# A change to a kernel

A Trainium2 kernel in raw Bass. Each change is traced through the code before it is run; then its result is given, and at the end why.

## The inputs

From the reference program:

~~~python
kernel_name = 'mk_gnn_resnorm_d2_gnn_r8_118ed0'
~~~

The reference program's inputs, by name, type and shape:

~~~text
x: float32 [6250, 256]
src: int32 [106250]
dst: int32 [106250]
edge_weight: float32 [106250]
edge_weight_n2: float32 [106250]
L0_gnn_gamma: float32 [256]
L0_gnn_beta: float32 [256]
L0_gnn_W_in: float32 [256, 256]
L0_gnn_b_in: float32 [256]
L0_gnn_W_out: float32 [256, 256]
L0_gnn_b_out: float32 [256]
L0_gnn_W_x2i: float32 [512, 512]
L0_gnn_b_x2i: float32 [512]
L0_gnn_W_h2h: float32 [256, 512]
L1_gnn_weight: float32 [256, 256]
L1_gnn_bias: float32 [256]
~~~

## The kernel

This version passes the check below. Parts that the changes do not touch are left out, as marked.

~~~python
import concourse.bass as bass
import concourse.mybir as mybir
from contextlib import ExitStack
P = 128
N, D, E = 6250, 256, 106250
NT = -(-N // P)
NTP = NT + 1
FULL = N // P
TAIL = N - FULL * P
CPG = 4
GE = CPG * P
NG = -(-(E // GE + NT) // 8) * 8
# ... lines 13 to 18 left out
MW = 260
MROWS = NU * UR + NG * GE - E
SPAN = 6
SPANS = FULL // SPAN
FIRST = 23
GATES = 3
RING = 4
# ... lines 26 to 43 left out
def need(engine, semaphore, value):
    if not isinstance(value, int) or value > 0:
        engine.wait_ge(semaphore, value)
def is_tile(t):
    return not isinstance(t, int) or 0 <= t < NT
def over_tiles(engine, step, after=0, lag=1, turn=2):
    peeled = -(-lag // turn)
    for t in range(turn * peeled):
        step(t, t % turn)
    with engine.Fori(peeled, FULL // turn) as i:
        for s in range(turn):
            step(turn * i + s, s)
    for t in range(FULL, FULL + 1 + after):
        step(t, t % turn)
def gnn_program(nc, x, src, dst, edge_weight, edge_weight_n2, gamma, beta, w_in, b_in, w_out, b_out,
                w_x2i, b_x2i, w_h2h, w_l1, b_l1, out):
    ctx = ExitStack()
    with ctx:
# ... lines 62 to 69 left out
        S = Semaphores()
# ... lines 71 to 77 left out
        node_a = sb("node_a", [P, NTP, D])
        node_c = sb("node_c", [P, NTP, MW])
        work = sb("work", [P, max(6 * NC + 4096, RING * CPG * MW + 4 * GE + RING * 4 * MW)])
        def area(at, shape, dt=F32):
            n = 1
            for d in shape:
                n *= d
            v = work[:, at:at + n]
            if len(shape) == 2:
                v = v.rearrange("p (a b) -> p a b", b=shape[1])
            elif len(shape) == 3:
                v = v.rearrange("p (a b c) -> p a b c", b=shape[1], c=shape[2])
            return v if dt == F32 else v.bitcast(dt)
        flat_c = node_c[:, :, :].rearrange("p t d -> p (t d)")
        def part_c(k, n=1):
            return flat_c[:, k * NC:(k + n) * NC]
        raw_si, raw_di = area(0, [NC], I32), area(NC, [NC], I32)
        raw_place = area(0, [NC])
        raw = [area((2 + k) * NC, [NC]) for k in range(4)]
# ... lines 97 to 110 left out
        w1 = sb("w1", [P, 2, D])
# ... lines 112 to 115 left out
        eps_c = sb("eps_c", [P, 1])
# ... lines 117 to 143 left out
        zeros = sb("zeros", [P, 1, MW])
        stage = sb("stage", [P, RING, CPG], I32)
        bn6, mv, rstd = sb("bn6", [P, 2, 6]), sb("mv", [P, 4, 2]), sb("rstd", [P, 4, 1])
        mv_all, rstd_all = sb("mv_all", [P, NT, 2]), sb("rstd_all", [P, NT])
        big = area(0, [RING, CPG, MW])
        hot_at = RING * CPG * MW
        hot = area(hot_at, [2, CPG, P])
        hot_b = [area(hot_at + 1024 + k * GE, [CPG, P]) for k in range(2)] + [v.rearrange("p (a b) -> p a b", b=P) for v in (bio_b, bx_b)]
        hot_w = area(hot_at + 1024, [2, CPG, P])
        tab = area(hot_at + 2048, [2, D])
        place_b = area(hot_at + 2560, [2, GE])
        extra = hot_at + 3584
        cx, cg, ct = (area(extra + a, [n]) for a, n in ((0, D), (D, 3 * D), (4 * D, D)))
        pair = area(hot_at + 2048, [RING, 4, MW])
        gates_in = columns[:, 8 * D:8 * D + GATES * 4 * D].rearrange("p (k n) -> p k n", k=GATES)
# ... lines 159 to 165 stand in the diff
        last_hot = [hot[:, k, :, :] for k in range(2)] + [area(hot_at + 2304 + k * GE, [CPG, P]) for k in range(LAST_HOTS - 2)]
        last_rows = [big[:, k, :, 0:D] for k in range(RING)] + [area(hot_at + 2304 + (LAST_HOTS - 2) * GE, [CPG, D])] + [
            columns[:, 4 * NU + k * CPG * D:4 * NU + (k + 1) * CPG * D].rearrange("p (j d) -> p j d", d=D)
            for k in range(LAST_ROWS - RING - 1)]
        xs, xt = area(6 * NC, [RING, 2 * D]), area(6 * NC + 3904, [D])
        shift_t, bio_t, w_t = area(6 * NC + 2048, [2, P]), area(6 * NC + 2304, [4, P]), area(6 * NC + 2880, [8, P])
        const_row = xs[0:1, 2:4, :]
        in_sums = node_a[:, :, :].rearrange("p t d -> p (t d)").rearrange("p (k n) -> p k n", k=2)
# ... lines 174 to 179 stand in the diff
        def halves(v):
            return v.rearrange("p (k n) -> p k n", k=2)
        def bank(name, n=1):
            return ctx.enter_context(nc.psum_tensor(name, [P, n * 2 * D], F32))
        ps, two_banks = [bank(f"ps{i}") for i in range(6)], bank("ps67", 2)
        ps += [two_banks[:, k * 2 * D:(k + 1) * 2 * D] for k in range(2)]
        picked = two_banks[:, 0:NC]
        def tile_of(table, t, d=D):
            return table[:, bass.ds(t, 1), 0:d].rearrange("p o d -> p (o d)")
        def row_view(v):
            return v.rearrange("(o n) -> o n", o=1)
        PLAIN, ALL = NG_PLAIN // RING, NG // RING
        PAIRS = NU // 2
        PAIRS_T = PAIRS // (PLAIN - FIRST)
        PACKED = NTP // 2
        LOW_BITS, WIN_BITS = 13, 6
        RANKED = 1 + (PACKED + 1) // 2
        BASES_T = 6
        LAST = NCH // CPG
        LAST_TURNS = LAST // RING
        LOADS_W = 11 * 16
        STATS = FULL // 2 + 1
        SUMMED = FULL // (2 * RING)
        SQUARED = SUMMED + 1 + FULL // 4
        SHIFTS = SQUARED + 5
# ... lines 205 to 210 stand in the diff
            sp.wait_ge(S["pads_set"], 1)
            full2 = (E - P * GE) // GE
            for a, to in ((src, raw_si), (dst, raw_di), (edge_weight, raw[2]), (edge_weight_n2, raw[3])):
                v = to.rearrange("p (h q) -> p h q", h=2)
                for s, d in ((a[0:P * GE].rearrange("(g q) -> g q", q=GE), v[:, 0, :]),
                             (a[P * GE:(P + full2) * GE].rearrange("(g q) -> g q", q=GE), v[0:full2, 1, :])):
                    sp.dma_start(d, s).then_inc(S["edges_loaded"], 16)
            sp.wait_ge(S["flagged"], 1)
            general = nc.sync.value_load(flag[0:1, 0:1], min_val=0, max_val=1)
            with sp.If(general):
                sp.wait_ge(S["re_empty"], 1)
                for g in range(NG // 16):
                    sp.dma_start(records[g * 16 * GE:(g + 1) * 16 * GE, :].rearrange("(p q) k -> p (q k)", p=P),
                                 rec[:, 0:16 * GE // P, :].rearrange("p q k -> p (q k)")).then_inc(S["re_cleared"], 16)
                sp.wait_ge(S["re_put"], 16 * NC)
# ... lines 226 to 241 left out
            sp.dma_start(xt[0:TAIL, :], x[FULL * P:N, :]).then_inc(S["xt_loaded"], 16)
# ... lines 243 to 259 left out
            def out_loads(g, s):
                need(sp, S["out_mm"], g - 1)
                r = nc.sync.value_load(low_tab[0:1, bass.ds(g, 1)], min_val=0, max_val=N - P)
# ... lines 263 to 265 left out
            def out_turn(i):
                for s in range(RING):
                    out_loads(RING * i + s, s)
                    if s == 2 and is_tile(i):
                        sp.wait_ge(S["c_h"], i + 1)
                        sp.wait_ge(S["c_turned"], i + 1)
                        if isinstance(i, int) and i + 1 == FULL:
                            sp.dma_start(cx[0:TAIL, :], x[FULL * P:N, :]).then_inc(S["cx_loaded"], 16)
                        elif is_tile(i + 1):
                            sp.dma_start(cx, x[bass.ds((i + 1) * P, P), :]).then_inc(S["cx_loaded"], 16)
                    if s == 3 and is_tile(i):
# ... lines 277 to 279 left out
            with sp.Fori(1, FULL - 1) as i:
                out_turn(i)
            for i in range(FULL - 1, PLAIN):
                out_turn(i)
            with sp.If(general):
                with sp.Fori(PLAIN, ALL) as i:
# ... lines 286 to 300 left out
            with sp.Fori(1, PAIRS // RING) as i:
                for k in range(RING):
                    back_load(RING * i + k, k)
            def gates_load(t, s):
# ... lines 305 to 307 left out
                if isinstance(t, int) and t == FULL:
                    sp.dma_start(gates_in[0:TAIL, s, 3 * D:4 * D], x[FULL * P:N, :]).then_inc(S[f"gates_load{s}"], 16)
# ... lines 310 to 313 left out
            sp.dma_start(const_b.rearrange("p k n -> p (k n)"),
                         const_rows.rearrange("(o k) n -> o (k n)", o=1).broadcast_to([P, 4 * D])).then_inc(S["const_moved"], 16)
            def x1_store(k, n=SPAN):
                sp.wait_ge(S["x1_made"], k * SPAN + n)
                sp.dma_start(x1_table[bass.ds(k * (SPAN * P), n * P), :].rearrange("(t p) d -> p t d", p=P),
                             node_c[:, bass.ds(k * SPAN, n), 0:D]).then_inc(S["x1_stored"], 16)
            for t in range(3 * SPAN):
                gates_load(t, t % GATES)
            with sp.Fori(3, SPANS) as i:
                for s in range(SPAN):
                    gates_load(SPAN * i + s, s % GATES)
                    if s == SPAN - 1:
                        x1_store(i - 3)
            gates_load(FULL, 0)
            for k in range(SPANS - 3, SPANS - 1):
                x1_store(k)
# ... lines 330 to 345 stand in the diff
            link = Chain(pool, S["constants"])
            nc.gpsimd.memset(ones[:, :], 1.0)
            link(nc.gpsimd.memset(ident[:, :], 0.0))
            link(nc.gpsimd.affine_select(out=ident[:, :], in_=ident[:, :], compare_op=ALU.not_equal, fill=1.0,
                                         base=0, pattern=[[-1, P]], channel_multiplier=1))
            link(nc.gpsimd.affine_select(out=upper[:, :], in_=ones[:, :], compare_op=ALU.is_gt, fill=0.0,
                                         base=0, pattern=[[1, P]], channel_multiplier=-1))
            nc.gpsimd.memset(zeros[:, :, :], 0.0)
            nc.gpsimd.memset(eps_c[:, :], EPS)
            nc.gpsimd.iota(iota[:, :], [[1, P]], base=0, channel_multiplier=0, allow_small_or_imprecise_dtypes=True)
            nc.gpsimd.iota(iota_u, [[UR, NU]], base=0, channel_multiplier=0, allow_small_or_imprecise_dtypes=True)
            nc.gpsimd.iota(pcol[:, :], [[0, 1]], base=0, channel_multiplier=1, allow_small_or_imprecise_dtypes=True)
            nc.gpsimd.iota(iota_w[:, :], [[1, NTP]], base=0, channel_multiplier=0,
                           allow_small_or_imprecise_dtypes=True).then_inc(S["constants"], 2)
            pool.wait_ge(S["flagged"], 1)
            general = nc.gpsimd.value_load(flag[0:1, 0:1], min_val=0, max_val=1)
            with pool.If(general):
                pool.wait_ge(S["re_cleared"], 16 * (NG // 16))
                with pool.Fori(0, NC // RING) as i:
                    pool.wait_ge(S["re_staged"], i + 1)
                    pool.sem_inc(S["may"], 1)
# ... lines 367 to 370 left out
            def gather(table, tag, lo, hi):
                with pool.Fori(lo, hi) as i:
                    for s in range(RING):
                        pool.wait_ge(S[f"{tag}_staged"], RING * i + s + 1)
                        pool.sem_inc(S["may"], 1)
# ... lines 376 to 381 left out
            pool.sem_inc(S["may"], 1)
            gather(x, "in", 0, FIRST)
            def scatter(lo, hi):
                with pool.Fori(lo, hi) as i:
                    for s in range(RING):
# ... lines 387 to 389 left out
                        pool.sem_inc(S["may"], 1)
# ... lines 391 to 395 left out
            pool.sem_inc(S["may"], 1)
# ... lines 397 to 402 left out
            def x_and_new(t, s):
                pool.wait_ge(S["gates_made"], t + 1)
                need(pool, S["e_y"], t - 1)
                pool.sem_inc(S["may"], 1)
                new = gb[:, s % 2, D:2 * D]
                nc.gpsimd.tensor_tensor(hn[:, s % 2, :], gates_in[:, s % GATES, 2 * D:3 * D], new, ALU.subtract).then_inc(S["hn_made"], 1)
                nc.gpsimd.tensor_tensor(xn[:, s % 2, :], new, gates_in[:, s % GATES, 3 * D:4 * D], ALU.add).then_inc(S["xn_made"], 1)
                y = tile_of(node_c, t)
                pool.wait_ge(S["hn_made"], t + 1)
                nc.gpsimd.tensor_tensor(y, hn[:, s % 2, :], gb[:, s % 2, 0:D], ALU.mult).then_inc(S["e_m"], 1)
                pool.wait_ge(S["xn_made"], t + 1)
                pool.wait_ge(S["e_m"], t + 1)
                pool.sem_inc(S["may"], 1)
                nc.gpsimd.tensor_tensor(y, y, xn[:, s % 2, :], ALU.add).then_inc(S["e_y"], 1)
            over_tiles(pool, x_and_new, turn=SPAN)
            pool.wait_ge(S["x1_ready"], 1)
            pool.sem_inc(S["may"], 1)
            pool.wait_ge(S["back_kept"], 2 * PAIRS)
            pool.sem_inc(S["may"], 1)
            for g in range(LAST):
                k = g % LAST_ROWS
                if g >= LAST_ROWS:
                    pool.wait_ge(S["second_mm"], g - LAST_ROWS + 1)
                    pool.sem_inc(S["may"], 1)
# ... lines 427 to 431 left out
        def _(act):
# ... lines 433 to 440 left out
            for d, s in ((wio[:, :, 0:D], w_in.rearrange("(k p) n -> p k n", p=P)),
# ... lines 442 to 444 left out
                         (w1[:, :, :], w_l1.rearrange("(k p) n -> p k n", p=P)),
# ... lines 446 to 454 left out
            def x_square(q, s, p=P, n=2):
                act.wait_ge(S["x_shifted"], q + 1)
                act.sem_inc(S["may"], 1)
                nc.scalar.activation(xs[0:p, s, 0:n * D], xs[0:p, s, 0:n * D], ACT.Square).then_inc(S["x_sq"], 1)
            def in_scale(i, s):
                act.wait_ge(S[f"in_rows{s}"], (i + 1) * 16 * CPG)
                act.sem_inc(S["may"], 1)
                for j in range(CPG):
                    last = nc.scalar.activation(big[:, s, j, 0:D], big[:, s, j, 0:D], ACT.Copy,
                                                scale=carried[:, bass.ds((RING * i + s) * CPG + j, 1), 1])
# ... lines 465 to 469 left out
            with act.Fori(0, X_SHIFT) as i:
                scale_turn(i)
            with act.Fori(X_SHIFT, X_SHIFT + XPAIRS // RING) as i:
# ... lines 473 to 475 left out
            x_square(XPAIRS, 0, TAIL, 1)
            scale_turn(X_SHIFT + XPAIRS // RING)
            act.wait_ge(S["x_var"], 1)
            nc.scalar.activation(scale_b[:, :], scale_b[:, :], ACT.Sqrt, bias=eps_c[:, :]).then_inc(S["x_var"], 1)
# ... lines 480 to 482 left out
            nc.scalar.activation(w_t[:, 0:4, :], ps[3][:, :].rearrange("p (k n) -> p k n", k=4), ACT.Copy)
            nc.scalar.activation(w_t[:, 4:8, :], ps[0][:, :].rearrange("p (k n) -> p k n", k=4), ACT.Copy).then_inc(S["prep_out"], 1)
            scale_turn(PREP + 2)
            act.wait_ge(S["prep_mm"], 2)
            nc.scalar.activation(bio_t, ps[1][:, :].rearrange("p (k n) -> p k n", k=4), ACT.Copy).then_inc(S["prep_out"], 1)
# ... lines 488 to 490 left out
            for k in range(2):
                last = nc.scalar.activation(const_row[:, k, :], ps[2 * k][0:1, :], ACT.Copy)
            last.then_inc(S["const_made"], 1)
            with act.Fori(PREP + 4, FIRST) as i:
                scale_turn(i)
            def out_turn(i, tiles):
                for s in range(RING):
# ... lines 498 to 500 left out
                    act.sem_inc(S["may"], 1)
                    for j in range(CPG):
                        b = ps[2 * (s % 2) + j // 2]
                        last = nc.scalar.activation(big[:, s, j, 0:D], b[:, (j % 2) * D:(j % 2 + 1) * D], ACT.Copy,
                                                    scale=carried[:, bass.ds(g * CPG + j, 1), 0])
                    last.then_inc(S["out_msg"], 1)
                    if s == 0 and tiles:
                        act.wait_ge(S["c_turned"], i + 1)
                        need(act, S["c_mm"], i)
                        nc.scalar.activation(ct, ps[6][:, 0:D], ACT.Copy).then_inc(S["c_out"], 1)
            act.wait_ge(S["slots_ready"], 1)
            out_turn(0, True)
            with act.Fori(1, NT) as i:
# ... lines 514 to 516 left out
            with act.If(general):
                with act.Fori(PLAIN, ALL) as i:
                    out_turn(i, False)
            def keep(q, k, n):
# ... lines 521 to 524 left out
                act.sem_inc(S["may"], 1)
                for u in range(2):
                    need(act, S["back_kept"], 2 * q + u)
                    nc.scalar.activation(back_id[:, bass.ds(to[u], 2)], pair[:, k, 2 * u:2 * u + 2, D + 3], ACT.Copy)
                    nc.scalar.activation(back[:, bass.ds(to[u], 2), :], pair[:, k, 2 * u:2 * u + 2, D + 1:D + 3],
                                         ACT.Copy).then_inc(S["back_kept"], 1)
            act.wait_ge(S["back_load0"], 16)
            act.sem_inc(S["may"], 1)
            nc.scalar.activation(back_id[:, 2 * NU - NT:2 * NU], zeros[:, 0, 0:NT], ACT.Copy)
            nc.scalar.activation(back[:, 2 * NU - NT:2 * NU, :].rearrange("p c k -> p (c k)"), zeros[:, 0, 0:2 * NT],
                                 ACT.Copy).then_inc(S["back_cleared"], 1)
            act.wait_ge(S["back_cleared"], 1)
            with act.Fori(0, PLAIN - FIRST) as i:
# ... lines 538 to 542 left out
            with act.If(general):
                with act.Fori(PLAIN, ALL) as i:
# ... lines 545 to 547 left out
            def gates_step(t, s):
                r = 1 - s
                if is_tile(t):
                    need(act, S["e_turned"], t - 1)
                    act.sem_inc(S["may"], 1)
                    nc.scalar.activation(node_rows[:, s, :], tile_of(node_c, t), ACT.Copy).then_inc(S["e_rows"], 1)
                if is_tile(t - 1):
                    need(act, S["e_mm"], t - 2)
                    nc.scalar.activation(st[:, r, 0:2, :], in_sums[:, :, bass.ds((t - 1) * P, P)], ACT.Copy)
                    act.wait_ge(S["e_turned"], t)
                    nc.scalar.activation(st[:, r, 2:4, :], halves(ps[r][:, 0:D]), ACT.Copy).then_inc(S["e_out"], 1)
                if is_tile(t - 3):
# ... lines 560 to 564 left out
                    nc.scalar.activation(in_sums[:, :, bass.ds((t - 3) * P, P)], halves(zeros[:, 0, 0:D]), ACT.Copy).then_inc(S["in_cleared"], 1)
            def deviation(k, n=SPAN):
                act.wait_ge(S["y_stats"], k + 1)
                act.sem_inc(S["may"], 1)
                nc.scalar.activation(rstd_all[:, bass.ds(k * SPAN, n)], mv_all[:, bass.ds(k * SPAN, n), 1], ACT.Sqrt,
                                     bias=eps_c[:, :]).then_inc(S["y_dev"], 1)
            for t in range(2 * SPAN):
                gates_step(t, t % 2)
            with act.Fori(2, SPANS) as i:
                for s in range(SPAN):
                    gates_step(SPAN * i + s, s % 2)
                    if s == 1:
                        deviation(i - 2)
            for t in range(FULL, FULL + 4):
                gates_step(t, t % 2)
                if t == FULL + 1:
                    deviation(SPANS - 2)
            deviation(SPANS - 1, SPAN + 1)
            def square_pair(k, s, p=P, n=2):
                act.wait_ge(S["x1_shifted"], k + 1)
                act.sem_inc(S["may"], 1)
                nc.scalar.activation(shifted[0:p, s, 0:n * D], shifted[0:p, s, 0:n * D], ACT.Square).then_inc(S["x1_sq"], 1)
            for i in range(0, FULL // 4):
                for s in range(2):
                    square_pair(2 * i + s, s)
# ... lines 590 to 608 stand in the diff
            pe.wait_ge(S["widest"], 1)
            nc.tensor.matmul(ps[6][:, 0:1], ones[:, :], widest[:, :], start=True, stop=True).then_inc(S["widest"], 1)
            def place_sums(ready, done):
                pe.wait_ge(ready, 1)
                nc.tensor.matmul(ps[6][:, 0:NTP], upper[:, :], cnt[:, :], start=True, stop=True)
                nc.tensor.matmul(ps[7][:, 0:NTP], ones[:, :], cnt[:, :], start=True, stop=True).then_inc(done, 1)
            pe.wait_ge(S["flagged"], 1)
            general = nc.tensor.value_load(flag[0:1, 0:1], min_val=0, max_val=1)
            def by_chunk(v):
                return v.rearrange("p (h j q) -> p h j q", h=2, j=CPG)
            with pe.If(general):
                for n in range(8):
                    if n:
                        pe.wait_ge(S["re_copied"], n)
                    for j in range(CPG):
                        last = nc.tensor.transpose(ps[6][:, j * P:(j + 1) * P], by_chunk(raw[n // 2])[:, n % 2, j, :], ident[:, :])
# ... lines 625 to 649 left out
            def x_sum(i, s):
                pe.wait_ge(S[f"xs_loaded{s}"], 16 * i)
                nc.tensor.matmul(ps[0][:, :], ones[:, :], xs[:, s, :], start=isinstance(i, int) and s == 0, stop=False).then_inc(S["x_used"], 1)
            def x_square_sum(i, s):
                pe.wait_ge(S["x_sq"], RING * (i - X_SHIFT) + s - 1)
                nc.tensor.matmul(ps[1][:, :], ones[:, :], xs[:, (s - 2) % RING, :], start=isinstance(i, int) and i == X_SHIFT and s == 2,
# ... lines 656 to 659 left out
            def last_square_sums(i, s):
                if s < 2:
                    x_square_sum(i, s)
                elif s == 2:
                    pe.wait_ge(S["x_sq"], XPAIRS + 1)
                    nc.tensor.matmul(ps[1][:, 0:D], ones[0:TAIL, :], xs[0:TAIL, 0, 0:D], start=False, stop=True).then_inc(S["x_sq_used"], 1)
            in_turn(0)
            in_turn(1, x_sum)
            with pe.Fori(2, 1 + XPAIRS // RING) as i:
                in_turn(i, x_sum)
            pe.wait_ge(S["xt_loaded"], 16)
            nc.tensor.matmul(ps[0][:, 0:D], ones[0:TAIL, :], xt[0:TAIL, :], start=False, stop=True).then_inc(S["x_sum"], 1)
            in_turn(X_SHIFT, first_square_sums)
            with pe.Fori(X_SHIFT + 1, X_SHIFT + XPAIRS // RING) as i:
# ... lines 674 to 753 left out
            with pe.Fori(1, NT) as i:
# ... lines 755 to 757 left out
            with pe.If(general):
                with pe.Fori(PLAIN, ALL) as i:
# ... lines 760 to 778 left out
            with pe.Fori(1, PLAIN - FIRST) as i:
                both_turn(i)
            with pe.If(general):
                with pe.Fori(PLAIN, ALL) as i:
                    in_turn(i)
            def gates_step(t, s):
                if is_tile(t):
                    pe.wait_ge(S["e_rows"], t + 1)
                    need(pe, S["e_out"], t - 1)
# ... lines 788 to 790 left out
                if is_tile(t - 1):
                    r = 1 - s
                    pe.wait_ge(S["e_out"], t)
                    need(pe, S["gate_sums"], t - 2)
                    for k in range(4):
                        last = nc.tensor.matmul(ps[2 + r][:, :], st[:, r, k, :], wx[:, k, :], start=k == 0, stop=k == 3)
                    last.then_inc(S["e_mm"], 1)
            over_tiles(pe, gates_step, 1)
            def x1_sums(i, s):
                pe.wait_ge(S["x1_made"], NT)
                t = 2 * (RING * i + s)
                nc.tensor.matmul(ps[6][:, :], ones[:, :], node_c[:, t:t + 2, 0:D], start=t == 0, stop=False)
            def last_x1_sum():
                nc.tensor.matmul(ps[6][:, 0:D], ones[0:TAIL, :], node_c[0:TAIL, FULL, 0:D], start=False, stop=True).then_inc(S["x1_sum"], 1)
# ... lines 805 to 807 left out
            def last_pair_sum(k, s):
                pe.wait_ge(S["x1_sq"], k + 1)
                nc.tensor.matmul(ps[7][:, 0:D], ones[0:TAIL, :], shifted[0:TAIL, s, 0:D], start=False, stop=True).then_inc(S["x1_sq_used"], 1)
# ... lines 811 to 828 left out
            def pairs(i, s):
                if s % 2:
                    pair_sum(2 * (i - SUMMED - 1) + s // 2, s // 2, first=isinstance(i, int) and i == SUMMED + 1 and s == 1)
            second_turn(SUMMED + 1, pairs)
            for i in range(SUMMED + 2, SQUARED):
                second_turn(i, pairs)
            second_turn(SQUARED)
            last_pair_sum(STATS - 1, 0)
            second_turn(SQUARED + 1)
            second_turn(SQUARED + 2)
            pe.wait_ge(S["d_var"], 3)
            for k in range(2):
                nc.tensor.transpose(ps[6][:, k * P:(k + 1) * P], mean_b[:, k * P:(k + 1) * P], ident[:, :])
                last = nc.tensor.transpose(ps[7][:, k * P:(k + 1) * P], scale_b[:, k * P:(k + 1) * P], ident[:, :])
            last.then_inc(S["d_turned"], 1)
            second_turn(SQUARED + 3)
            pe.wait_ge(S["w1_scaled"], 1)
            for k in range(2):
                last = nc.tensor.matmul(ps[7][:, 0:D], mean_t[:, k, :], w1[:, k, :], start=k == 0, stop=k == 1)
# ... lines 848 to 861 stand in the diff
            V = nc.vector
            V.memset(raw_si[:, GE:2 * GE], NT * P)
            V.memset(raw_di[:, GE:2 * GE], N - 1)
            V.memset(raw[2][:, GE:2 * GE], 0.0)
            V.memset(raw[3][:, GE:2 * GE], 0.0)
            link(V.memset(xs[0:1, 0, 0:1], 0.0))
            dve.sem_inc(S["pads_set"], 1)
            V.memset(node_a[:, :, :], 0.0)
            dve.wait_ge(S["edges_loaded"], 16 * 12)
            V.tensor_copy(raw[0], raw_si)
            link(V.tensor_copy(raw[1], raw_di))
            def mean_of(to, sums, n=N):
                link(V.tensor_scalar(to[:, :], sums[:, 0:D], 1.0 / n, None, ALU.mult))
                link(V.scalar_tensor_tensor(to[:, :], sums[:, D:2 * D], 1.0 / n, to[:, :], ALU.mult, ALU.add))
            def by_half(v):
# ... lines 877 to 881 left out
            link(V.tensor_tensor(wide[:, :], dhigh[:, :], dlow[:, :], ALU.subtract))
# ... lines 883 to 888 left out
            with dve.If(general):
# ... lines 890 to 911 left out
                with dve.Fori(0, NTP) as w:
# ... lines 913 to 916 left out
                    chain(V.tensor_tensor(mask, scan, mask, ALU.mult))
# ... lines 918 to 924 left out
                sub(V.tensor_tensor(starts[:, :], ends[:, :], alig[:, :], ALU.subtract))
                sub(V.scalar_tensor_tensor(basew[:, :], starts[:, :], -1.0, ps[6][:, 0:NTP], ALU.add, ALU.add))
                with dve.Fori(0, NTP) as w:
                    chain = Chain(dve, S["re_base"], w * 2)
                    chain(V.tensor_scalar(mask, win, iota_w[:, bass.ds(w, 1)], basew[:, bass.ds(w, 1)], ALU.is_equal, ALU.mult))
                    chain(V.tensor_tensor(rank, rank, mask, ALU.add))
                def hand(i):
                    need(dve, S["re_put"], i * 16 * RING)
                    dve.sem_inc(S["may"], 1)
# ... lines 934 to 938 left out
                with dve.Fori(1, NC // RING) as i:
# ... lines 940 to 956 left out
            link(V.tensor_scalar(dlow[:, :], dlow[:, :], float(N - P), None, ALU.min))
            link(V.tensor_copy(dlowi[:, :], dlow[:, :]))
            for hh in range(2):
                c = slice(hh * GE, (hh + 1) * GE)
                last = V.tensor_scalar(raw_place[:, c], raw[1][:, c], dlow[:, hh:hh + 1], None, ALU.subtract)
# ... lines 962 to 964 left out
            for n in range(10):
                k, hh = n // 2, n % 2
                dve.wait_ge(S["columns_turned"], n + 1)
                c = slice(hh * NC // 2, (hh + 1) * NC // 2)
# ... lines 969 to 971 left out
                if n == 1:
                    dve.wait_ge(S["columns_copied"], 2)
                    link(V.tensor_scalar(src_id, win_b, float(N - 1), None, ALU.min))
# ... lines 975 to 984 left out
            link(V.scalar_tensor_tensor(half_win, upper_half, -float(PACKED), win, ALU.mult, ALU.add))
            link(V.tensor_scalar(half_unit, upper_half, 4095.0, 1.0, ALU.mult, ALU.add))
# ... lines 987 to 989 left out
            def x_shift(i, s):
                def run():
# ... lines 992 to 994 left out
                    V.tensor_tensor(v, v, mean, ALU.subtract).then_inc(S["x_shifted"], 1)
                return run
            def x_shift_last():
                dve.wait_ge(S["x_sq_used"], XPAIRS - RING + 1)
                V.tensor_tensor(xs[0:TAIL, 0, 0:D], xt[0:TAIL, :], mean_b[0:TAIL, :], ALU.subtract).then_inc(S["x_shifted"], 1)
# ... lines 1000 to 1003 left out
            def x_affine():
                dve.wait_ge(S["x_var"], 2)
                link(V.reciprocal(scale_b[:, :], scale_b[:, :]))
                dve.wait_ge(S["weights"], LOADS_W)
                link(V.tensor_tensor(scale_b[:, :], scale_b[:, :], gamma_b[:, :], ALU.mult))
                link(V.tensor_tensor(mean_b[:, :], mean_b[:, :], scale_b[:, :], ALU.mult))
                link(V.tensor_tensor(mean_b[:, :], beta_b[:, :], mean_b[:, :], ALU.subtract))
                dve.sem_inc(S["x_var"], 1)
            def keep_affine():
                dve.wait_ge(S["affine_turned"], 1)
                V.tensor_copy(dev[:, :], ps[0][:, 0:D].rearrange("p (k n) -> p k n", k=2)[:, :, 0])
                link(V.tensor_copy(shift_t, halves(ps[0][:, D:2 * D])))
                dve.sem_inc(S["affine_kept"], 1)
            def add_biases():
# ... lines 1018 to 1020 left out
                for k in range(2):
                    last = V.tensor_scalar(wh[:, k, :], wh[:, k, :], dev[:, k:k + 1], None, ALU.mult)
                link(last)
                dve.sem_inc(S["biases"], 1)
            def scale_product(c):
                dve.wait_ge(S["prep_mm"], 3 + c)
                for k in range(2):
                    last = V.tensor_scalar(wx[:, 2 * c + k, :], ps[1 + 2 * k][:, :], dev[:, k:k + 1], None, ALU.mult)
# ... lines 1029 to 1035 left out
            def two_lows(i, s):
                v = V.value_load(low_two[0:1, bass.ds(2 * i + s // 2, 1)], min_val=0, max_val=((N - P) << LOW_BITS) + N - P)
                return [(v & ((1 << LOW_BITS) - 1)).with_bounds(min_val=0, max_val=N - P),
                        (v >> LOW_BITS).with_bounds(min_val=0, max_val=N - P)]
            def add_in(g, s, low):
# ... lines 1041 to 1043 left out
                V.tensor_tensor(o, o, halves(ps[4 + s % 2][:, 0:D]), ALU.add).then_inc(S["in_added"], 1)
            def in_turn(i, beside=(), first=False, last=False):
                for s in range(RING):
# ... lines 1047 to 1055 left out
                    if not (first and s == 0):
                        add_in(g - 1, (s - 1) % RING, lows[(s - 1) % 2])
                        if not (last and s > 0):
                            dve.sem_inc(S["may"], 1)
# ... lines 1060 to 1062 left out
            def in_start(lo):
                dve.sem_inc(S["may"], 1)
                for s in range(RING):
                    stage_in(lo * RING + s, s)
            def in_end(hi):
                add_in(hi * RING - 1, RING - 1, two_lows(hi - 1, 2)[1])
            def rank_steps(k):
# ... lines 1070 to 1074 left out
                def pick():
                    V.tensor_scalar(cnt[:, bass.ds(k, 1)], scan[:, NC - 1:NC], 0.0, None, ALU.add)
                    return V.scalar_tensor_tensor(picked, half_win, iota_w[:, bass.ds(k, 1)], scan, ALU.is_equal, ALU.mult)
                return [step(0, lambda: V.scalar_tensor_tensor(picked, half_win, iota_w[:, bass.ds(k, 1)], half_unit,
                                                               ALU.is_equal, ALU.mult)),
# ... lines 1080 to 1082 left out
            def base_steps(w):
# ... lines 1084 to 1088 left out
                return [step(0, lambda: V.tensor_scalar(picked, win, iota_w[:, bass.ds(w, 1)], basew[:, bass.ds(w, 1)],
                                                        ALU.is_equal, ALU.mult)),
# ... lines 1091 to 1101 left out
            with dve.Fori(1, X_SHIFT) as i:
                in_turn(i, in_order(rank_steps(2 * i - 2) + rank_steps(2 * i - 1)))
            x_mean()
            with dve.Fori(X_SHIFT, RANKED - 1) as i:
# ... lines 1106 to 1121 left out
            link(V.tensor_tensor(half_unit, half_unit, rank, ALU.subtract))
            link(V.tensor_tensor(half_unit, half_unit, upper_half, ALU.mult))
# ... lines 1124 to 1130 left out
            link(V.tensor_tensor(starts[:, :], ends[:, :], alig[:, :], ALU.subtract))
            link(V.scalar_tensor_tensor(basew[:, :], starts[:, :], -1.0, ps[6][:, 0:NTP], ALU.add, ALU.add))
            link(V.tensor_tensor(diag[:, :], ends[:, :], ident[:, 0:NTP], ALU.mult))
# ... lines 1134 to 1137 left out
            link(V.tensor_tensor(endsc, endsc, ident[:, 0:NTP], ALU.mult))
# ... lines 1139 to 1141 left out
            link(V.tensor_tensor(aligc, alig[:, :], aligc, ALU.subtract))
            link(V.tensor_scalar(scan[:, 0:NCH], iota_c[:, 0:NCH], endcol_c[:, :], None, ALU.is_ge))
            link(V.tensor_tensor(aligc, aligc, ident[:, 0:NTP], ALU.mult))
# ... lines 1145 to 1157 left out
            for u in (2, 1, 0):
                link(V.scalar_tensor_tensor(wins_f[:, :], wins_f[:, :], float(1 << WIN_BITS), wins[:, :, u], ALU.mult, ALU.add))
            link(V.tensor_copy(four_wins[:, :], wins_f[:, :]))
            for lo, hi, w in ((0, 2 * D, ps[3]), (2 * D, NCH, ps[0])):
                f, w = row_f[:, lo // 4:hi // 4], w[0:1, 0:hi - lo].rearrange("p (n u) -> p n u", u=4)
                link(V.tensor_copy(f, w[:, :, 3]))
                for u in (2, 1, 0):
                    link(V.scalar_tensor_tensor(f, f, float(1 << WIN_BITS), w[:, :, u], ALU.mult, ALU.add))
            link(V.tensor_copy(chunk_wins[:, :], row_f[:, 0:NCH // 4]))
            link(V.tensor_tensor(row_f, iota_u[0:1, :], ps[2][0:1, 0:NU], ALU.subtract))
            dests = row_f.rearrange("p (q u) -> p q u", u=2)
            link(V.scalar_tensor_tensor(dests[:, :, 0], dests[:, :, 1], float(1 << DEST_BITS), dests[:, :, 0], ALU.mult, ALU.add))
            link(V.tensor_scalar(two_dests[:, :], dests[:, :, 0], 1.0 / P, None, ALU.mult))
# ... lines 1171 to 1182 left out
            def turn_slots(lo, hi):
                a, m, h = slot[:, lo:hi], mask_i[:, lo:hi], scan_i[:, lo:hi]
                link(V.tensor_copy(a, rank[:, lo:hi]))
# ... lines 1186 to 1198 left out
            def out_turn(i, tiles):
                for s in range(RING):
# ... lines 1201 to 1205 left out
                    dve.sem_inc(S["may"], 1)
# ... lines 1207 to 1216 left out
                    if s == 0 and tiles:
# ... lines 1218 to 1221 left out
                        chain(V.tensor_tensor(row, cx, scale_b[:, :], ALU.mult))
# ... lines 1223 to 1228 left out
            with dve.Fori(1, NT) as i:
                out_turn(i, True)
            n = PLAIN - NT
            for i in range(n):
                V.memset(node_c[:, i * low_tiles // n:(i + 1) * low_tiles // n, :], 0.0).then_inc(S["sums_zeroed"], 1)
                out_turn(NT + i, False)
            with dve.If(general):
                with dve.Fori(PLAIN, ALL) as i:
# ... lines 1237 to 1241 left out
            V.tensor_copy(in_w[:, :], ps[6][:, 0:NT])
            V.memset(node_c[:, low_tiles:NTP, :], 0.0).then_inc(S["sums_zeroed"], 1)
# ... lines 1244 to 1257 left out
            def add_back(q, k, u, w):
                dve.wait_ge(S["back_mm"], 2 * q + u + 1)
                need(dve, S["back_added"], 2 * q + u)
                o = tile_of(node_c, w, SUMS)
                V.tensor_tensor(o, o, ps[2 * (k % 2) + u][:, 0:SUMS], ALU.add).then_inc(S["back_added"], 1)
            def both_turn(i, first=False, last=False):
                for s in range(RING):
                    g, m = RING * (FIRST + i) + s, 2 * s
                    q = PAIRS_T * i + m
                    lag = not (first and s == 0)
                    if lag:
# ... lines 1269 to 1272 left out
                    if lag:
# ... lines 1274 to 1278 left out
                    if not last:
                        dve.sem_inc(S["may"], 1)
# ... lines 1281 to 1289 left out
            with dve.Fori(1, PLAIN - FIRST - 1) as i:
# ... lines 1291 to 1295 left out
            with dve.If(general):
                in_start(PLAIN)
                in_turn(PLAIN, first=True)
                with dve.Fori(PLAIN + 1, ALL - 1) as i:
# ... lines 1300 to 1307 left out
            def stats(y, t, s):
                dve.wait_ge(S["e_y"], t + 1)
                need(dve, S["e_mv"], t - 1)
                dve.sem_inc(S["may"], 1)
                V.bn_stats(bn6[:, s, :], y).then_inc(S["e_bn"], 1)
            def mean_var(t, s):
                dve.wait_ge(S["e_bn"], t + 1)
                need(dve, S["mv_kept"], t - 1)
                dve.sem_inc(S["may"], 1)
                V.bn_aggr(mv[:, s, :], bn6[:, s, :]).then_inc(S["e_mv"], 1)
            def gates_step(t, s):
                r = 1 - s
                if is_tile(t - 1):
                    chain = Chain(dve, S["u_chain"], 2 * (t - 1))
                    dve.wait_ge(S["e_mm"], t)
                    need(dve, S["gates_made"], t - 2)
                    dve.sem_inc(S["may"], 1)
                    u = ub[:, r, :]
                    chain(V.scalar_tensor_tensor(u, const_b[:, 0, :], in_w[:, bass.ds(t - 1, 1)], ps[2 + r][:, :], ALU.mult, ALU.add))
                    chain(V.scalar_tensor_tensor(u, const_b[:, 1, :], node_c[:, bass.ds(t - 1, 1), D], u, ALU.mult, ALU.add))
                    b = (now[0][1] - 1 if now[0] else t - 1) % GATES
                    dve.wait_ge(S[f"gates_load{b}"], gates_loads(t))
                    V.tensor_tensor(u, u, gates_in[:, b, 0:2 * D], ALU.add).then_inc(S["gate_sums"], 1)
                if is_tile(t - 4):
                    stats(tile_of(node_c, t - 4), t - 4, s)
                if is_tile(t - 5):
                    dve.wait_ge(S["e_mv"], t - 4)
                    V.tensor_scalar(mv_all[:, bass.ds(t - 5, 1), :].rearrange("p a d -> p (a d)"), mv[:, r, :], 0.0, None,
                                    ALU.add).then_inc(S["mv_kept"], 1)
                if is_tile(t - 4):
                    mean_var(t - 4, s)
            def gates_loads(t):
                if isinstance(t, int):
                    return 32 * ((t - 1) // GATES + 1)
                i, s = now[0]
                return 32 * (SPAN // GATES * i + (s - 1) // GATES + 1)
            def normalise(t):
                V.tensor_scalar(tile_of(node_c, t), tile_of(node_c, t), mv_all[:, bass.ds(t, 1), 0], rstd_all[:, bass.ds(t, 1)],
                                ALU.subtract, ALU.mult).then_inc(S["x1_made"], 1)
            def inverse(k, n=SPAN):
                dve.wait_ge(S["y_dev"], k + 1)
                dve.sem_inc(S["may"], 1)
                r = rstd_all[:, bass.ds(k * SPAN, n)]
                V.reciprocal(r, r).then_inc(S["y_rstd"], 1)
# ... lines 1352 to 1358 left out
            now = [None]
# ... lines 1360 to 1371 left out
            with dve.Fori(3, SPANS) as i:
                for s in range(SPAN):
                    now[0] = i, s
# ... lines 1375 to 1381 left out
            now[0] = None
            for t in range(FULL, FULL + SPAN):
                if t == FULL + 2:
                    inverse(SPANS - 2)
                gates_step(t, t % 2)
                if t == FULL + 3:
# ... lines 1388 to 1390 left out
            for t in range(FULL - SPAN - 3, FULL - SPAN):
# ... lines 1392 to 1394 left out
            for t in range(FULL - SPAN, NT):
# ... lines 1396 to 1399 left out
            def shift_pair(k, s):
                need(dve, S["x1_sq_used"], k - 1)
                mean = mean_b[:, :].rearrange("p (o d) -> p o d", o=1).broadcast_to([P, 2, D])
                V.tensor_tensor(shifted[:, s, :].rearrange("p (t d) -> p t d", t=2), node_c[:, bass.ds(2 * k, 2), 0:D], mean,
                                ALU.subtract).then_inc(S["x1_shifted"], 1)
            def shift_last(k, s):
                dve.wait_ge(S["x1_sq_used"], k - 1)
                V.tensor_tensor(shifted[0:TAIL, s, 0:D], node_c[0:TAIL, FULL, 0:D], mean_b[0:TAIL, :],
                                ALU.subtract).then_inc(S["x1_shifted"], 1)
            def variance():
                dve.wait_ge(S["x1_sq_used"], STATS)
                mean_of(scale_b, ps[7], N - 1)
                dve.sem_inc(S["d_var"], 1)
            def inverse_deviation():
                dve.wait_ge(S["d_var"], 2)
                link(V.tensor_scalar(scale_b[:, :], scale_b[:, :], 1e-4, None, ALU.add))
                link(V.reciprocal(scale_b[:, :], scale_b[:, :]))
                dve.sem_inc(S["d_var"], 1)
            def scale_weights():
                dve.wait_ge(S["d_turned"], 1)
                V.tensor_scalar(mean_t, halves(ps[6][:, 0:D]), -1.0, None, ALU.mult)
                link(V.tensor_copy(dev[:, :], ps[7][:, 0:D].rearrange("p (k n) -> p k n", k=2)[:, :, 0]))
                for k in range(2):
                    last = V.tensor_scalar(w1[:, k, :], w1[:, k, :], dev[:, k:k + 1], None, ALU.mult)
# ... lines 1424 to 1428 left out
            def add_shift(t, n):
                bias = b1_b[:, :].rearrange("p (o d) -> p o d", o=1).broadcast_to([P, n, D])
                o = node_c[:, bass.ds(t, n), 0:D]
                V.tensor_tensor(o, o, bias, ALU.add).then_inc(S["x1_biased"], 1)
                dve.wait_ge(S["x1_biased"], 3 * (t // 2 if isinstance(t, int) else now[0] - SHIFTS) + 1)
                for u in range(n):
                    o = tile_of(node_c, t + u)
                    V.scalar_tensor_tensor(o, mean_b[:, :], node_c[:, bass.ds(t + u, 1), D + 1], o, ALU.mult, ALU.add).then_inc(S["x1_biased"], 1)
            def hot_second(g):
                need(dve, S["second_mm"], g - LAST_HOTS + 1)
                for j in range(CPG):
                    last = V.tensor_scalar(last_hot[g % LAST_HOTS][:, j, :], iota[:, :], back[:, g * CPG + j:g * CPG + j + 1, 1],
                                           back[:, g * CPG + j:g * CPG + j + 1, 0], ALU.is_equal, ALU.mult)
                last.then_inc(S["second_hot"], 1)
            def add_second(g, wins):
                dve.wait_ge(S["second_mm"], g + 1)
                for k, w in enumerate(wins):
                    need(dve, S["second_adds"], g * CPG + k)
                    last = V.tensor_tensor(tile_of(node_a, w), tile_of(node_a, w),
# ... lines 1448 to 1474 left out
            variance()
            second_turn(SQUARED + 1)
            inverse_deviation()
            second_turn(SQUARED + 2)
            scale_weights()
            second_turn(SQUARED + 3)
            keep_shift()
            second_turn(SQUARED + 4)
            for i in range(SHIFTS, SHIFTS + FULL // 2):
                now[0] = i
                add_shift(2 * (i - SHIFTS), 2)
                second_turn(i)
            add_shift(FULL, 1)
            for i in range(SHIFTS + FULL // 2, LAST_TURNS - 1):
                second_turn(i)
# ... lines 1490 to 1524 stand in the diff
def kernel(**inputs):
    import numpy as _np
    import concourse.bacc as _bacc
    from concourse import mybir as _mybir
    from concourse.bass_utils import run_bass_kernel_spmd as _run
    nc = _bacc.Bacc("TRN2", target_bir_lowering=False, num_devices=1)
    arrays, args = {}, []
    for name in _INS:
        a = _np.ascontiguousarray(inputs[name])
        arrays[f"in_{name}"] = a
        args.append(nc.dram_tensor(f"in_{name}", a.shape, _mybir.dt.from_np(a.dtype), kind="ExternalInput").ap())
    args.append(nc.dram_tensor("out_0", (N, D), _mybir.dt.float32, kind="ExternalOutput").ap())
    gnn_program(nc, *args)
    r = _run(nc, [arrays], core_ids=[0])
    return r.results[0]["out_0"]
~~~

## The check

Each version is built for the chip and then run in the instruction-level simulator with its race detector on. The run must end, and the outputs must be finite and agree with the reference within bounds. A version can fail by a data race, a semaphore race, a deadlock, NaN or inf, wrong values, a read of memory that it has not written, or a refusal by the build. The simulator fills memory that was never written with NaN and refuses most reads of bytes that still belong to an earlier tile.

## Change 1, to the kernel above

~~~diff
--- before.py
+++ after.py
@@ -159,7 +159,7 @@
         ub, gb = area(2048, [2, 2 * D]), area(3072, [2, 2 * D])
         st = area(hot_at, [2, 4, P])
         node_rows = area(hot_at + 2048, [2, D])
-        result = area(3072, [4, D])
+        result = area(0, [2 * RING, D])
         xn, hn = area(hot_at + 1024, [2, D]), area(hot_at + 1536, [2, D])
         shifted = area(hot_at + 1024, [2, 2 * D])
         mean_t = area(hot_at + 2048, [2, P])
@@ -174,6 +174,7 @@
         low_tiles = NTP // 2
         in_w_row = flat_c[0:1, low_tiles * MW:low_tiles * MW + NTP * P]
         in_w = sb("in_w", [P, NT])
+        neg_mean = in_w
         const_b = area(0, [2, 2 * D])
         def hot_flat(h):
             return hot[:, h, :, :].rearrange("p a b -> p (a b)")
@@ -205,6 +206,9 @@
         XPAIRS = FULL // 2
         X_SHIFT = 1 + XPAIRS // RING
         PREP = RANKED + 1
+        BATCHES = -(-NT // RING)
+        def batch(b):
+            return range(b * RING, min((b + 1) * RING, NT))
         block = ctx.enter_context(nc.Block())
         @block.sync
         def _(sp):
@@ -330,16 +334,17 @@
             x1_store(SPANS - 1, SPAN + 1)
             sp.wait_ge(S["x1_stored"], 16 * SPANS)
             sp.sem_inc(S["x1_ready"], 1)
-            def result_store(t, s):
-                sp.wait_ge(S["result"], t + 1)
-                if isinstance(t, int) and t == FULL:
-                    sp.dma_start(out[FULL * P:N, :], result[0:TAIL, s, :]).then_inc(S[f"result_stored{s}"], 16)
+            for b in range(BATCHES):
+                t, r = b * RING, b % 2 * RING
+                sp.wait_ge(S["result"], b + 1)
+                if b < BATCHES - 1:
+                    sp.dma_start(out[t * P:(t + RING) * P, :].rearrange("(t p) d -> p t d", p=P),
+                                 result[:, r:r + RING, :]).then_inc(S[f"result_stored{b % 2}"], 16)
                 else:
-                    sp.dma_start(out[bass.ds(t * P, P), :], result[:, s, :]).then_inc(S[f"result_stored{s}"], 16)
-            over_tiles(sp, result_store, turn=4)
-            sp.wait_ge(S["result_stored0"], 16 * (FULL // 4 + 1))
-            for s in range(1, 4):
-                sp.wait_ge(S[f"result_stored{s}"], 16 * (FULL // 4))
+                    for lo, hi in ((0, TAIL // 16 * 16), (TAIL // 16 * 16, TAIL)):
+                        sp.dma_start(out[t * P + lo:t * P + hi, :], result[lo:hi, r, :]).then_inc(S[f"result_stored{b % 2}"], 16)
+            sp.wait_ge(S["result_stored0"], 16 * (BATCHES // 2 + 2))
+            sp.wait_ge(S["result_stored1"], 16 * (BATCHES // 2))
             sp.wait_ge(S["zero_rows"], 16 * NTP)
         @block.gpsimd
         def _(pool):
@@ -590,19 +595,22 @@
             square_pair(FULL // 2, 0, TAIL, 1)
             act.wait_ge(S["d_var"], 1)
             nc.scalar.activation(scale_b[:, :], scale_b[:, :], ACT.Sqrt).then_inc(S["d_var"], 1)
-            act.wait_ge(S["second_done"], 1)
-            def second_step(t, s):
-                if is_tile(t):
-                    act.wait_ge(S["e_mm"], NT + t - 1)
-                    act.sem_inc(S["may"], 1)
-                    nc.scalar.activation(st[:, s % 2, 0:2, :], halves(tile_of(node_a, t)), ACT.Copy).then_inc(S["e_out"], 1)
-                if is_tile(t - 3):
-                    r = (s - 3) % 4
-                    act.wait_ge(S["e_mv"], NT + t - 2)
-                    need(act, S["result"], t - 6)
-                    act.sem_inc(S["may"], 1)
-                    nc.scalar.activation(rstd[:, r, :], mv[:, r, 1:2], ACT.Sqrt, bias=eps_c[:, :]).then_inc(S["l_dev"], 1)
-            over_tiles(act, second_step, 3, lag=7, turn=4)
+            def last_deviation(b):
+                act.wait_ge(S["e_mv"], NT + batch(b)[-1] + 1)
+                act.sem_inc(S["may"], 1)
+                ts = slice(batch(b)[0], batch(b)[-1] + 1)
+                nc.scalar.activation(rstd_all[:, ts], mv_all[:, ts, 1], ACT.Sqrt, bias=eps_c[:, :]).then_inc(S["l_dev"], 1)
+            def last_normalise(b):
+                act.wait_ge(S["l_rstd"], b + 1)
+                need(act, S[f"result_stored{b % 2}"], b // 2 * 16)
+                act.sem_inc(S["may"], 1)
+                for t in batch(b):
+                    last = nc.scalar.activation(result[:, t % (2 * RING), :], node_c[:, t, 0:D], ACT.Identity,
+                                                bias=neg_mean[:, t:t + 1], scale=rstd_all[:, t:t + 1])
+                last.then_inc(S["result"], 1)
+            for b in range(BATCHES):
+                last_deviation(b)
+                last_normalise(b)
         @block.tensor
         def _(pe):
             pe.wait_ge(S["constants"], 5)
@@ -848,14 +856,13 @@
             last.then_inc(S["shift_mm"], 1)
             for i in range(SQUARED + 4, LAST_TURNS):
                 second_turn(i)
-            def second_step(t, s):
-                if is_tile(t):
-                    pe.wait_ge(S["e_out"], NT + t + 1)
-                    pe.wait_ge(S["e_y"], NT + t - 1)
-                    for k in range(2):
-                        last = nc.tensor.matmul(ps[2 + s][:, 0:D], st[:, s, k, :], w1[:, k, :], start=k == 0, stop=k == 1)
-                    last.then_inc(S["e_mm"], 1)
-            over_tiles(pe, second_step)
+            pe.wait_ge(S["second_done"], 1)
+            for t in range(NT):
+                if t >= 8:
+                    pe.wait_ge(S["e_y"], NT + t - 7)
+                for k in range(2):
+                    last = nc.tensor.matmul(ps[t % 8][:, 0:D], node_a[:, t, k * P:(k + 1) * P], w1[:, k, :], start=k == 0, stop=k == 1)
+                last.then_inc(S["e_mm"], 1)
         @block.vector
         def _(dve):
             link = Chain(dve, S["dve_chain"])
@@ -1490,35 +1497,28 @@
             second_turn(LAST_TURNS - 1)
             dve.wait_ge(S["x1_biased"], 3 * (FULL // 2) + 2)
             dve.sem_inc(S["second_done"], 1)
-            def second_step(t, s):
-                r, two = (s - 1) % 2, (s - 2) % 4
-                if is_tile(t - 4):
-                    dve.wait_ge(S["l_dev"], t - 3)
-                    V.reciprocal(rstd[:, s, :], rstd[:, s, :]).then_inc(S["l_rstd"], 1)
-                if is_tile(t - 1):
-                    y = tile_of(node_c, t - 1)
-                    dve.wait_ge(S["e_mm"], NT + t)
-                    V.tensor_tensor(y, y, ps[2 + r][:, 0:D], ALU.add).then_inc(S["e_y"], 1)
-                if is_tile(t - 2):
-                    stats(tile_of(node_c, t - 2), NT + t - 2, two % 2)
-                if is_tile(t - 4):
-                    need(dve, S[f"result_stored{s}"], 16 * ((t - 4) // 4) if isinstance(t, int) else 16 * (now[0] - 1))
-                    dve.wait_ge(S["l_rstd"], t - 3)
-                    V.tensor_scalar(result[:, s, :], tile_of(node_c, t - 4), mv[:, s, 0:1], rstd[:, s, :],
-                                    ALU.subtract, ALU.mult).then_inc(S["result"], 1)
-                if is_tile(t - 2):
+            def last_scale(b):
+                ts = slice(batch(b)[0], batch(b)[-1] + 1)
+                dve.wait_ge(S["l_dev"], b + 1)
+                dve.sem_inc(S["may"], 1)
+                link(V.reciprocal(rstd_all[:, ts], rstd_all[:, ts]))
+                V.scalar_tensor_tensor(neg_mean[:, ts], mv_all[:, ts, 0], -1.0, rstd_all[:, ts], ALU.mult, ALU.mult).then_inc(S["l_rstd"], 1)
+            for t in range(NT + 5):
+                if t < NT:
+                    dve.wait_ge(S["e_mm"], NT + t + 1)
+                    V.tensor_tensor(node_c[:, t, 0:D], node_c[:, t, 0:D], ps[t % 8][:, 0:D], ALU.add).then_inc(S["e_y"], 1)
+                if 0 <= t - 1 < NT:
+                    dve.wait_ge(S["e_y"], NT + t)
+                    dve.wait_ge(S["e_mv"], NT + t - 2)
+                    V.bn_stats(bn6[:, (t - 1) % 2, :], node_c[:, t - 1, 0:D]).then_inc(S["e_bn"], 1)
+                if 0 <= t - 2 < NT:
                     dve.wait_ge(S["e_bn"], NT + t - 1)
-                    need(dve, S["result"], t - 5)
                     dve.sem_inc(S["may"], 1)
-                    V.bn_aggr(mv[:, two, :], bn6[:, two % 2, :]).then_inc(S["e_mv"], 1)
-            for t in range(8):
-                second_step(t, t % 4)
-            with dve.Fori(2, FULL // 4) as i:
-                now[0] = i
-                for s in range(4):
-                    second_step(4 * i + s, s)
-            for t in range(FULL, FULL + 5):
-                second_step(t, t % 4)
+                    V.bn_aggr(mv_all[:, t - 2, :], bn6[:, (t - 2) % 2, :]).then_inc(S["e_mv"], 1)
+                if t >= 7 and t % RING == 3 and t < NT + 3:
+                    last_scale(t // RING - 1)
+                if t == NT + 4:
+                    last_scale(BATCHES - 1)
 _INS = ["x", "src", "dst", "edge_weight", "edge_weight_n2", "L0_gnn_gamma", "L0_gnn_beta", "L0_gnn_W_in",
         "L0_gnn_b_in", "L0_gnn_W_out", "L0_gnn_b_out", "L0_gnn_W_x2i", "L0_gnn_b_x2i", "L0_gnn_W_h2h",
         "L1_gnn_weight", "L1_gnn_bias"]
~~~

### Trace

1. Hunks in order.
- `result` moves from `area(3072, [4, D])` to `area(0, [2 * RING, D])`, which is `work` floats 0..2047.
- `neg_mean = in_w` is an alias of a `[P, 49]` SBUF tensor.
- `BATCHES` and `batch(b)` are new.
- SP stores one batch of four tiles per DMA, using `result` and `result_stored0/1`.
- ACT loses the copies into `st` and the wait on `second_done`. It gains `last_deviation` on `mv_all`/`rstd_all`, and `last_normalise` into `result`.
- PE reads `node_a` directly and cycles through `ps[t % 8]`, with waits on `second_done` and `e_y`.
- DVE has a static loop over 54 trips, with `bn6`, `mv_all`, `last_scale` and `neg_mean`.

2. Constants. N=6250 gives FULL=48, NT=49, TAIL=106, NTP=50. BATCHES is ceil(49/4)=13, and `batch(12)` is only tile 48. Batches 0..11 are full and cover tiles 0..47.

3. SP totals. Even batches 0,2,..,10 give six increments of 16 on `result_stored0`. Batch 12 gives two more, for partitions 0:96 and 96:106. The total is 128, and the final wait is 16*(6+2)=128. Odd batches 1..11 give 96, and the wait is 16*6=96. Rows 6144..6249 are covered by the two tail DMAs. For b=3, r=4, and ACT writes slots 12%8=4..7; for b=12, r=0 and 48%8=0. The slots agree, and the `"(t p) d -> p t d"` shape is [128,4,256] on both sides.

4. Can ACT overwrite `result` before its store has landed? `need(act, S[f"result_stored{b % 2}"], b // 2 * 16)` gives 16 for b=2, the full store of b=0. For b=12 it gives 96, all six earlier even stores. The store of b=10 is issued only after `result` 11, which follows ACT's wait for 80, so no later DMA can fill an earlier count. The slot is protected by full counts.

5. What lived at floats 0..2047? `const_b` (0..1023) was read by the gates step. `big` slots 0 and 1 serve as `last_rows`, filled by gathers and read by PE. The first ACT write needs `l_rstd` 1, behind DVE adds that need `e_mm` NT+1, which PE issues after all its second turns. A gather read by a matmul had already landed. Nothing old is live there. `ub`/`gb` start at 2048 and are dead too.

6. PE operands. Formerly `st[:, s, 0:2, :]` received the two halves of `node_a` tile t, and `st[:, s, k, :]` was the stationary operand. Now `node_a[:, t, k * P:(k + 1) * P]` is that half itself, [128,128] fp32 in SBUF. Output [128,256] is 1 KiB, inside one bank. `start` on k=0 opens each group, one group per bank at a time. The product is unchanged.

7. Bank reuse. At t=8 PE waits `e_y` NT+1, the add of tile 0 that read ps[0]. At t=48 it waits NT+41, which is the add of tile 40, bank 0 again. `e_y` stood at NT from the pool's gates step, which finished before this phase, so pool increments cannot meet these waits.

8. The matmuls of the first eight tiles write all eight banks behind `second_done` alone. Are earlier readers finished? ps[6] and ps[7] were read in `scale_weights` and `mean_of` under `link`, several turns earlier. The banks of the last second turns are read by `add_second`, where each add waits for the previous one through `second_adds`. Whether the very last add is waited for before `dve.sem_inc(S["second_done"], 1)` lies in the left-out part of `add_second`. This matters because a sequencer increment is not a completion signal for the engine, as the Trainium skill's PSUM page says. The old ACT read of `node_a` and old PE writes to ps[2], ps[3] hung on the same signal. The printed lines show no missing wait, but this remains a residual risk.

9. DVE adds. `node_c` was last written under `x1_biased`: 24 pairs times 3 plus 2 is 74, and the wait `3 * (FULL // 2) + 2` is 74. The add of tile t waits `e_mm` NT+t+1, its own matmul.

10. DVE statistics. At trip t, `bn_stats` of tile t-1 waits `e_y` NT+t, so that add is complete. It overwrites `bn6[(t-1)%2]`, last read by the aggregate of t-3, whose count is NT+t-2, exactly the wait. At t=1 the wait is only NT-1=48, while `bn6[0]` was read by gates tile 48. The gates `mean_var` copy for that tile already waited `e_mv` 49, which covers it. `bn_aggr` of t-2 waits `e_bn` NT+t-1, its own count. The last aggregate is tile 48 at trip 50.

11. `last_scale` trips: t=7 gives b=0, 11 gives 1, and 51 gives 11 (51<52). Trip 53 gives 12. All 13 occur once and in order. For b=0, ACT needs `e_mv` NT+4, raised at trip 5, before trip 7. For b=11 it needs NT+48 at trip 49; for b=12, NT+49 at trip 50. For b up to 10, ACT's `last_deviation(b+1)` follows `last_normalise(b)`, which needs DVE trip 4b+7; its own input arrives at trip 4b+9, and DVE asks for the result at 4b+11; for b=11 these are trips 51, 50 and 53. SP never waits on anything later than the batch that it stores. No cycle appears.

12. Same-engine reads on DVE. Could the `[P, 4]` mean be stale in `scalar_tensor_tensor`? Trip 4b+7 has already waited `e_mv` NT+4b+5, beyond NT+4b+4. For b=12, `l_dev` 13 carries ACT's wait on NT+49. The in-place reciprocal is passed to `link` before its reader, the chain used throughout. That ordering holds.

13. Cross-engine bytes. ACT reads `mv_all[:, ts, 1]` of batch b while DVE writes tiles past the batch, so the bytes are disjoint. `rstd_all` had its last reader in `normalise`, long before, and `mv_all` had its ACT reader in `deviation`, closed by `y_dev`. `in_w` was last read in the gates sums; `neg_mean` columns are written before `l_rstd`, which ACT awaits.

14. ACT arithmetic: `Identity` computes scale*y + bias = y*rstd - mean*rstd, equal to the old subtract-then-multiply apart from rounding. Scale and bias are fp32 `[128,1]` operands, which ACTIVATE accepts; the ScalarE page of the Trainium skill lists copy and identity as filler in every table set. The variance still gets `bias=eps_c`. Tail partitions 106..127 of tile 48 are computed as before and never stored.

15. Removed waits: `e_out` is no longer raised above NT, and its last-phase waiter in PE is gone. ACT's old waits on `result` are gone, and `mv`/`rstd` have no remaining user in this phase. `result_stored2/3` have neither raiser nor waiter.

16. Weighing. Counts, slots, banks and values agree on all printed lines. The riskiest new access is PE's early use of all eight banks, closed by `pe.wait_ge(S["second_done"], 1)` provided that the hidden tail of `add_second` waits for its final add. A data race there is the only failure in sight; a pass is the expected result.

Verdict before the run: it passes the check (chance of passing: 82 in 100).

### Result

The version passed the check. It also gave the right result on a Trainium2 chip.

## Why change 1 passed

A near version deadlocked:

~~~text
DeadlockException: Deadlock detected!
simulate(): machine quiescent with 5 timeline(s) still parked — deadlock:
  Core 0: DVE waits for ACT, ACT waits for DVE.
  The program has branches, so an instruction said to be still to come may never run.
  Core 0: DVE is stuck at I-32582 (EventSemaphore, just before kernel.py:1504): l_dev (Sem202) is 12 and must be >= 13. ACT I-8445 (Activation, kernel.py:602) would add 1, but comes 6 instructions after I-8438, where ACT is stuck.
[cut]
~~~

From that version to this one:

~~~diff
--- before.py
+++ after.py
@@ -1516,5 +1516,5 @@
                     dve.sem_inc(S["may"], 1)
                     V.bn_aggr(mv_all[:, t - 2, :], bn6[:, (t - 2) % 2, :]).then_inc(S["e_mv"], 1)
-                if t >= 7 and t % RING == 3 and t < NT + 2:
+                if t >= 7 and t % RING == 3 and t < NT + 3:
                     last_scale(t // RING - 1)
                 if t == NT + 4:
~~~

The place that could most easily have broken is the hand-over between ACT and DVE, once per batch. ACT runs `last_deviation(b)` and then `last_normalise(b)`, which waits `l_rstd` for b + 1. DVE must therefore call `last_scale` once for each of the 13 batches, in order.

With NT = 49, the guard `t < NT + 3` admits trips 7, 11, .., 47, 51, which are batches 0 to 11. `if t == NT + 4:` adds batch 12 at trip 53.

The near version had `t < NT + 2`, so trip 51 failed the test 51 < 51 and batch 11 was skipped. At trip 53, `last_scale(BATCHES - 1)` waited `l_dev` for 13. ACT had done deviations 0 to 11, hence the message's "is 12 and must be >= 13". The missing increment is the activation in `last_deviation(12)`, which comes after `last_normalise(11)`. ACT is likely stuck there, wanting `l_rstd` 12 while only 11 calls had raised it; the printed part of the message does not show ACT's semaphore. The deciding rule comes from the code: each wait for b + 1 needs that many calls. The message confirms the cycle.

The trace in hindsight. The forecast was right. Step 11 decided it: it lists trip 51 as "(51<52)" and counts all 13 batches, the very trip that the near version lost.

Step 12 is false for b=11. At trip 51 the guard `0 <= t - 1 < NT` fails, so that trip waits on no `e_mv`, and the last such wait, at trip 49, is for NT+47, one short of the NT+48 of tile 47. The order still holds, because `dve.wait_ge(S["l_dev"], b + 1)` carries ACT's wait on `e_mv` NT+48, as the step says only for b=12. 

Step 8 rested partly on left-out lines, the tail of `add_second`. Its doubt about the last `add_second` is settled for the simulator by the clean race check. The right result on the chip is consistent with that but does not prove the order on every schedule.

To carry over. When per-tile waits become per-batch hand-overs driven by a trip guard, list the trips that pass the guard up to the last full and the partial batch. Check that every batch is served once and in the order in which the other engine waits.
